# Regrouping the edge pipeline of the three GNN layers: eight gather slots per block, the partial last block padded to a full one, and the index, one-hot and semaphore bookkeeping that follows

A Trainium2 kernel in raw Bass, reviewed for correctness before it was run.

## The reference

~~~python
import numpy as np
import jax
import jax.numpy as jnp
def _softmax(x, axis=-1):
    return jax.nn.softmax(x, axis=axis)
def _gelu(x):
    return jax.nn.gelu(x, approximate=True)
def _silu(x):
    return jax.nn.silu(x)
def _sigmoid(x):
    return jax.nn.sigmoid(x)
def _layernorm(x, axis=-1, eps=1e-05):
    m = jnp.mean(x, axis=axis, keepdims=True)
    v = jnp.var(x, axis=axis, keepdims=True)
    return (x - m) / jnp.sqrt(v + eps)
def _scatter_add(tgt, idx, src, axis=0):
    return tgt.at[idx].add(src)
def _segment_sum(src, seg, n):
    return jax.ops.segment_sum(src, seg, n)
kernel_name = 'mk_gnn_resnorm_d2_gnn_r8_68098b'
def setup_inputs(seed: int=0):
    np.random.seed(seed)
    _w = jnp.asarray
    def _rec_inputs():
        import jax
        import jax.numpy as jnp
        _gk = jax.random.key(seed)
        x = -8.776e-05 + 1 * jax.random.normal(jax.random.fold_in(_gk, 1), (6250, 512), jnp.float32)
        src = jax.random.randint(jax.random.fold_in(_gk, 2), (100000,), 0, 6250, jnp.int32)
        dst = jnp.minimum((6250 * jax.random.uniform(jax.random.fold_in(_gk, 3), (100000,)) ** 2.0).astype(jnp.int32), 49999)
        _o = jnp.argsort(dst, stable=True)
        src = src[_o]
        dst = dst[_o]
        return (x, src, dst)
    x, src, dst = _rec_inputs()
    def _L0_gnn_setup():
        import jax, jax.numpy as jnp
        import numpy as np
        def _gcn_conv(x, edge_index, W, b):
            N = x.shape[0]
            loops = jnp.arange(N, dtype=edge_index.dtype)
            src = jnp.concatenate([edge_index[0], loops])
            dst = jnp.concatenate([edge_index[1], loops])
            deg = jax.ops.segment_sum(jnp.ones_like(dst, dtype=x.dtype), dst, num_segments=N)
            dinv = jnp.where(deg > 0, jax.lax.rsqrt(deg), 0.0)
            norm = dinv[src] * dinv[dst]
            xw = x @ W
            msgs = norm[:, None] * xw[src]
            out = jax.ops.segment_sum(msgs, dst, num_segments=N)
            return out + b
        key = jax.random.key(seed)
        ks = jax.random.split(key, 8)
        N, E = (1250, 20000)
        IN, OUT, TC = (512, 512, 256)
        x = jax.random.normal(ks[0], (N, IN), dtype=jnp.float32)
        t_emb = jax.random.normal(ks[1], (TC,), dtype=jnp.float32)
        edge_index = jax.random.randint(ks[2], (2, E), 0, N, dtype=jnp.int64)
        W = jax.random.normal(ks[3], (IN, OUT), dtype=jnp.float32) / np.sqrt(IN)
        b = jnp.zeros((OUT,), dtype=jnp.float32)
        Wt = jax.random.normal(ks[4], (TC, OUT), dtype=jnp.float32) / np.sqrt(TC)
        bt = jnp.zeros((OUT,), dtype=jnp.float32)
        return {'x': x, 't_emb': t_emb, 'edge_index': edge_index, 'W': W, 'b': b, 'Wt': Wt, 'bt': bt}
    _L0_gnn_all = _L0_gnn_setup()
    _L0_gnn_in = {k: v for k, v in _L0_gnn_all.items() if k in ('t_emb', 'W', 'b', 'Wt', 'bt')}
    del _L0_gnn_all
    def _L1_gnn_setup():
        import jax, jax.numpy as jnp
        import numpy as np
        N_NODES = 6250
        N_EDGES = 100000
        D_IN = 512
        D_OUT = 512
        def sage_conv(x, src, dst, Wl, Wr, b, num_nodes):
            msg = x[src]
            summed = jax.ops.segment_sum(msg, dst, num_segments=num_nodes)
            cnt = jax.ops.segment_sum(jnp.ones((src.shape[0],), dtype=x.dtype), dst, num_segments=num_nodes)
            mean = summed / jnp.maximum(cnt, 1.0)[:, None]
            return mean @ Wl.T + x @ Wr.T + b
        key = jax.random.key(seed)
        ks = jax.random.split(key, 8)
        s = 1.0 / np.sqrt(D_IN)
        x = jax.random.normal(ks[0], (N_NODES, D_IN), dtype=jnp.float32)
        edge_index = jax.random.randint(ks[1], (2, N_EDGES), 0, N_NODES, dtype=jnp.int64)
        Wl1 = jax.random.normal(ks[2], (D_OUT, D_IN), dtype=jnp.float32) * s
        Wr1 = jax.random.normal(ks[3], (D_OUT, D_IN), dtype=jnp.float32) * s
        b1 = jnp.zeros((D_OUT,), dtype=jnp.float32)
        Wl2 = jax.random.normal(ks[4], (D_IN, D_OUT), dtype=jnp.float32) * s
        Wr2 = jax.random.normal(ks[5], (D_IN, D_OUT), dtype=jnp.float32) * s
        b2 = jnp.zeros((D_IN,), dtype=jnp.float32)
        return {'x': x, 'edge_index': edge_index, 'Wl1': Wl1, 'Wr1': Wr1, 'b1': b1, 'Wl2': Wl2, 'Wr2': Wr2, 'b2': b2}
    _L1_gnn_all = _L1_gnn_setup()
    _L1_gnn_in = {k: v for k, v in _L1_gnn_all.items() if k in ('Wl1', 'Wr1', 'b1', 'Wl2', 'Wr2', 'b2')}
    del _L1_gnn_all
    return {'x': x, 'src': src, 'dst': dst, 'L0_gnn_t_emb': _L0_gnn_in['t_emb'], 'L0_gnn_W': _L0_gnn_in['W'], 'L0_gnn_b': _L0_gnn_in['b'], 'L0_gnn_Wt': _L0_gnn_in['Wt'], 'L0_gnn_bt': _L0_gnn_in['bt'], 'L1_gnn_Wl1': _L1_gnn_in['Wl1'], 'L1_gnn_Wr1': _L1_gnn_in['Wr1'], 'L1_gnn_b1': _L1_gnn_in['b1'], 'L1_gnn_Wl2': _L1_gnn_in['Wl2'], 'L1_gnn_Wr2': _L1_gnn_in['Wr2'], 'L1_gnn_b2': _L1_gnn_in['b2']}
def reference(x, src, dst, L0_gnn_t_emb, L0_gnn_W, L0_gnn_b, L0_gnn_Wt, L0_gnn_bt, L1_gnn_Wl1, L1_gnn_Wr1, L1_gnn_b1, L1_gnn_Wl2, L1_gnn_Wr2, L1_gnn_b2):
    import jax
    import jax.numpy as jnp
    def _L0_gnn_ref(x, t_emb, edge_index, W, b, Wt, bt):
        import jax, jax.numpy as jnp
        import numpy as np
        def _gcn_conv(x, edge_index, W, b):
            N = x.shape[0]
            loops = jnp.arange(N, dtype=edge_index.dtype)
            src = jnp.concatenate([edge_index[0], loops])
            dst = jnp.concatenate([edge_index[1], loops])
            deg = jax.ops.segment_sum(jnp.ones_like(dst, dtype=x.dtype), dst, num_segments=N)
            dinv = jnp.where(deg > 0, jax.lax.rsqrt(deg), 0.0)
            norm = dinv[src] * dinv[dst]
            xw = x @ W
            msgs = norm[:, None] * xw[src]
            out = jax.ops.segment_sum(msgs, dst, num_segments=N)
            return out + b
        h = _gcn_conv(x, edge_index, W, b)
        time_emb = t_emb @ Wt + bt
        return h + time_emb
    def _L1_gnn_ref(x, edge_index, Wl1, Wr1, b1, Wl2, Wr2, b2):
        import jax, jax.numpy as jnp
        import numpy as np
        N_NODES = 6250
        N_EDGES = 100000
        D_IN = 512
        D_OUT = 512
        def sage_conv(x, src, dst, Wl, Wr, b, num_nodes):
            msg = x[src]
            summed = jax.ops.segment_sum(msg, dst, num_segments=num_nodes)
            cnt = jax.ops.segment_sum(jnp.ones((src.shape[0],), dtype=x.dtype), dst, num_segments=num_nodes)
            mean = summed / jnp.maximum(cnt, 1.0)[:, None]
            return mean @ Wl.T + x @ Wr.T + b
        src, dst = (edge_index[0], edge_index[1])
        n = x.shape[0]
        h = sage_conv(x, src, dst, Wl1, Wr1, b1, n)
        h = jax.nn.relu(h)
        return sage_conv(h, src, dst, Wl2, Wr2, b2, n)
    edge_index = jnp.stack([src, dst])
    x = _layernorm(x + _L0_gnn_ref(x, L0_gnn_t_emb, edge_index, L0_gnn_W, L0_gnn_b, L0_gnn_Wt, L0_gnn_bt), axis=-1)
    x = _layernorm(x + _L1_gnn_ref(x, edge_index, L1_gnn_Wl1, L1_gnn_Wr1, L1_gnn_b1, L1_gnn_Wl2, L1_gnn_Wr2, L1_gnn_b2), axis=-1)
    return x
_drawn_inputs = setup_inputs
def setup_inputs(seed=0):
    import zlib
    import numpy as np
    out = dict(_drawn_inputs(seed))
    spreads = {'L0_gnn_b': (0.0, 0.1),
     'L0_gnn_bt': (0.0, 0.1),
     'L1_gnn_b1': (0.0, 0.1),
     'L1_gnn_b2': (0.0, 0.1)}
    factors = {}
    for name, (base, spread) in spreads.items():
        noise = np.random.default_rng([zlib.crc32(name.encode()), seed]).standard_normal(out[name].shape)
        drawn = base * np.exp(spread * noise) if base else spread * noise
        out[name] = jnp.asarray(drawn.astype(out[name].dtype))
    for name, factor in factors.items():
        out[name] = (out[name] * factor).astype(out[name].dtype)
    return out
~~~

## The kernel before

This version passed the check below.

Parts that the change does not touch are left out, as marked.

~~~python
import concourse.bass as bass
from concourse import mybir
from contextlib import ExitStack
def gnn_resnorm(nc, x, src, dst, t_emb, w0, b0, wt, bt, wl1t, wr1t, b1, wl2t, wr2t, b2, out):
    fp32, bf16 = mybir.dt.float32, mybir.dt.bfloat16
    i32, i16 = mybir.dt.int32, mybir.dt.int16
    ALU, ACT = mybir.AluOpType, mybir.ActivationFunctionType
    N, D = x.shape
    E = src.shape[0]
    P = 128
    T = -(-N // P)
    TAIL = N - (T - 1) * P
    KD = D // P
    KE = t_emb.shape[0] // P
    EPS = 1e-5
    H = P // 2
    WT = 2 * T
    WIN_BITS = 127
    assert WT + 1 <= WIN_BITS
    CH = 2
    GROUP = CH * P
    SLOTS = 10
    HR = 5
    REAL = -(-E // GROUP)
    NG = REAL + 1
    NBLK = REAL // SLOTS
    TAIL_GROUP = NBLK * SLOTS
    assert REAL == TAIL_GROUP + 1 and NBLK % 2 == 1
    NC = NG * CH
    QC = 7
    CQ = NC // QC
    NW = TAIL_GROUP // HR
    SB = -(-NG // P)
    PR = 2
    SORT_GAP = 6500
    HID = 2
    LAG = 3
    FIN_AT, DEV_AT, NORM_AT = 3, 4, 6
    NL = 3
    ROUND_HALVES = 60
    assert ROUND_HALVES < NW
    EC = -(-E // P)
    TWOS = [(t, min(2, T // 7 - t % (T // 7))) for t in range(T) if t % (T // 7) % 2 == 0]
    PAIRS = len(TWOS) // 7
    assert len(TWOS) == 7 * PAIRS
    HB = 34
    EPAD = NG * GROUP
    NB, BT = 7, T // 7
    assert EC % HB == 0 and NB * BT == T and EC // HB % 2 == 1
    assert CQ * QC == NC and CQ <= P and EPAD > P * EC
    ctx = ExitStack()
    with ctx:
        def sb(name, shape, dt, scope=ctx):
            return scope.enter_context(nc.sbuf_tensor(name, shape, dt))
        def pb(name, shape, dt):
            return ctx.enter_context(nc.psum_tensor(name, shape, dt))
        def sem(name):
            return ctx.enter_context(nc.semaphore(name))
        src_rows = nc.dram_tensor("src_rows", [NG, GROUP], i32, kind="Internal").ap()
        dst_rows = nc.dram_tensor("dst_rows", [NG, GROUP], i32, kind="Internal").ap()
        table0 = nc.dram_tensor("table0", [T * P, D], fp32, kind="Internal").ap()
        rows32 = [nc.dram_tensor(f"rows32_{n}", [(T + 3) * P, D], fp32, kind="Internal").ap() for n in range(1, NL)]
        tables = [table0] + rows32
        X = sb("X", [P, T, D], fp32)
        idx_tab = sb("idx_tab", [P, (NBLK + 1) * SLOTS * CH], fp32)
        dst_tab = sb("dst_tab", [P, NC], i16)
        dst_end = sb("dst_end", [P, CH], fp32)
        win_base = sb("win_base", [P, WT + 1], fp32)
        ended = sb("ended", [1, 1 + NG], i32)
        halves = sb("halves", [1, 2 + NW], i32)
        end_at = sb("end_at", [1, WT], i32)
        dst_rel = sb("dst_rel", [P, (NBLK + 1) * SLOTS * CH], bf16)
        rooted = sb("rooted", [1, 2 + NW], i32)
        b_all = sb("b_all", [P, D], fp32)
        ones = sb("ones", [P, P], fp32)
# ... lines 76 to 84 left out
        unsorted = sb("unsorted", [1, 8], i32)
        idx_ring = sb("idx_ring", [P, 2 * SLOTS * CH], i32)
        early = ExitStack()
        dst_nat = sb("dst_nat", [P, EC], i32, early)
# ... lines 89 to 92 left out
        iota_lo = sb("iota_lo", [P, P, HB], bf16, early)
        oh_lo = sb("oh_lo", [P, 2, P, HB], bf16, early)
        oh_hi = sb("oh_hi", [P, 2, T, HB], bf16, early)
        dst_next = sb("dst_next", [P, EC], i32, early)
        own_win_i = sb("own_win_i", [P, EC], i32, early)
        next_win_i = sb("next_win_i", [P, EC], i32, early)
        own_win = sb("own_win", [P, EC], bf16, early)
        next_win = sb("next_win", [P, EC], bf16, early)
        falls = sb("falls", [P, EC], bf16, early)
        fall_sum = sb("fall_sum", [P, 1], fp32, early)
        hpad = sb("hpad", [1, EPAD - E], i32, early)
        early.close()
        mid = ExitStack()
        dst_f = sb("dst_f", [P, NC], fp32, mid)
        ended_f = sb("ended_f", [P, SB * P], fp32, mid)
        assert 4 * (NC + SB * P) <= 4 * SLOTS * CH * H + 4 * CH * H
        stage = sb("stage", [P, 2, BT, D], fp32, mid)
        cnt = sb("cnt", [P, T], fp32, mid)
        n_w = sb("n_w", [P, T, 2], fp32, mid)
        end_w = sb("end_w", [P, WT], fp32, mid)
        grp_f = sb("grp_f", [P, 2, WT], fp32, mid)
        grp_i = sb("grp_i", [P, 2, WT], i32, mid)
        grp_s = sb("grp_s", [P, 2, WT], i32, mid)
        end_g = sb("end_g", [P, WT], fp32, mid)
        iota_w = sb("iota_w", [P, WT + 1], fp32, mid)
        iota_s = sb("iota_s", [P, SB], fp32, mid)
        pick = sb("pick", [P, SB + 2, WT], fp32, mid)
        ended_s = sb("ended_s", [P, SB], fp32, mid)
        ended_h = sb("ended_h", [P, 1], fp32, mid)
        ended_t = sb("ended_t", [P, 1], fp32, mid)
        rooted_w = sb("rooted_w", [P, 2], fp32, mid)
# ... lines 124 to 133 left out
        mid.close()
        oh = sb("oh", [P, SLOTS, CH, H], fp32)
        oh_next = sb("oh_next", [P, CH, H], fp32)
        W = sb("W", [P, 2, KD, D], fp32)
        selfbuf = sb("selfbuf", [P, D], fp32)
# ... lines 139 to 158 left out
        sort.close()
        raw = sb("raw", [P, SLOTS, CH, D], fp32)
        sum_ps = pb("sum_ps", [P, D], fp32)
        aggT_ps = pb("aggT_ps", [P, D], fp32)
# ... lines 163 to 168 left out
        names = """edges_copied pad_made dst_loaded x_loaded consts_made oh_ready oh_used hist_done deg_made
            total_ps rows_loaded rows_cast src_ps dst_ps tabs_made loads_done bias_ps b0_made b0_all_ps bias_made x_biased ended_made
            staged_act staged_dve stage_stored0 stage_stored1 zero_stored wl_loaded wr_loaded chain oh_made
            self_loaded sum_ready half_taken agg_ready aggT_done aggT_ready prod_ready prod_read next_made next_used
            own_added selfT_done selfT_ready root_ready root_added root_taken
            mean_ready squares_made rstd_ready norm_ready x_stored h_stored h_ready x_reloaded idx_copied
            out_stored ended_ps ended_copied base_ps rel_made b_loaded end_copied b2_added slot_claimed x_tail_zero""".split()
        names += """order_read order_ps order_known sort_loaded sort_consts sort_oh_made sort_ranked sort_placed
            sort_counted sort_scattered sort_taken sort_read sort_made sort_done""".split()
        S = {n: sem(n) for n in names}
        slot_full = [sem(f"slot_full{n}") for n in range(SLOTS)]
        slot_read = [sem(f"slot_read{n}") for n in range(SLOTS)]
        block = ctx.enter_context(nc.Block())
        X2 = X[:, :, :].rearrange("p t d -> p (t d)")
        def tile_of_x(t1):
            return X2[:, bass.ds(t1 * D - D, D)]
        def fills(n, L):
            return L * (NBLK + (n == 0))
        def free_again(n, L, uses):
            return L * (NBLK + (n in (0, SLOTS - 1))) + 1 + uses
        def own_loads(L):
            return (0, 0, T + 2, 2 * T + 5)[L]
        def column(per_node, t1):
            return per_node[:, bass.ds(t1 - 1, 1)]
        def product(L, t1):
            return prod_ps[:, bass.ds(((t1 + T * L) % PR) * D, D)]
        def hidden(t1):
            return hbuf[:, :, :].rearrange("p b d -> p (b d)")[:, bass.ds((t1 % HID) * D, D)]
        def ended_before(which, g, groups):
            return nc.values_load_multi_w_load_instructions(
                ended[0:1, bass.ds(g, groups + 1)], engines=[which], min_val=0, max_val=WT,
                skip_runtime_bounds_check_because="a count of the windows, made by a sum of as many comparisons")[1]
        def halves_before(which, b):
            return nc.values_load_multi_w_load_instructions(
                halves[0:1, bass.ds(b * (SLOTS // HR), SLOTS // HR + 1)], engines=[which], min_val=0, max_val=WT,
                skip_runtime_bounds_check_because="a count of the windows, made by a sum of as many comparisons")[1]
        def last_half(which):
            return nc.values_load_multi_w_load_instructions(
                halves[0:1, NW:NW + 2], engines=[which], min_val=0, max_val=WT,
                skip_runtime_bounds_check_because="a count of the windows, made by a sum of as many comparisons")[1]
        def rooted_before(which, b):
            return nc.values_load_multi_w_load_instructions(
                rooted[0:1, bass.ds(b * (SLOTS // HR), SLOTS // HR + 1)], engines=[which], min_val=0, max_val=T + 1,
                skip_runtime_bounds_check_because="held between 0 and T + 1 when it is made")[1]
        def tile_at(w1, lag):
            return nc.s_assert_within(((w1 + 1) >> 1) - (lag + 1) // 2, 1, T, skip_runtime_bounds_check_because="the first windows are left out")
        def each(eng, first, end, part, most=WT):
            with eng.If(end > first):
                with eng.Fori(first & WIN_BITS, end) as w:
                    part(nc.s_assert_within(w + 1, 1, most, skip_runtime_bounds_check_because="a window or tile of the graph"))
                eng.nop()
        def load_columns(eng, buf, skip):
            for p0, p1 in ((0, P // 16 * 14), (P // 16 * 14, P - 1)):
                eng.dma_start(buf[p0:p1, :], dst[p0 * EC + skip:p1 * EC + skip].rearrange("(p c) -> p c", c=EC)
# ... lines 223 to 229 left out
        def _(sp):
# ... lines 231 to 254 left out
            sp.wait_ge(S["order_known"], 1)
            with sp.If(sp.value_load(unsorted[0:1, 0:1], min_val=0, max_val=EPAD) > 0):
                for rows, buf in ((src_rows, sort_src), (dst_rows, sort_dst)):
                    flat = rows.rearrange("g e -> (g e)")
# ... lines 259 to 281 left out
            for n, (first, many) in enumerate(TWOS):
                b, k = first // BT, first % BT
                sp.wait_ge(S["staged_act"], n + 1)
                sp.wait_ge(S["staged_dve"], first + many - n - 1)
                sp.dma_start(table0[first * P:(first + many) * P, :].rearrange("(t p) d -> p t d", p=P),
                             stage[:, b % 2, k:k + many, :]).then_inc(stored[b % 2], 16)
            sp.wait_ge(S["tabs_made"], 2)
            sp.wait_ge(S["b0_made"], 1)
# ... lines 290 to 305 left out
            load_weights(0, wl2t, "wl_loaded")
            with sp.Fori(0, T - 1) as t:
                t1 = nc.s_assert_within(t + 1, 1, T - 1, skip_runtime_bounds_check_because="not the last tile")
                sp.wait_ge(S["norm_ready"], t1 + T)
                sp.dma_start(out[bass.ds(t1 * P - P, P), :], tile_of_x(t1)).then_inc(S["out_stored"], 16)
# ... lines 311 to 314 left out
        def _(pool):
# ... lines 316 to 321 left out
            nc.gpsimd.memset(ended[0:1, 0:1], 0)
            nc.gpsimd.memset(halves[0:1, 0:1], 0)
            nc.gpsimd.memset(dst_rel[:, NC:(NBLK + 1) * SLOTS * CH], -1.0)
            nc.gpsimd.memset(rooted[0:1, 0:1], 0)
            nc.gpsimd.memset(idx_tab[:, NC:(NBLK + 1) * SLOTS * CH], 0.0)
            nc.gpsimd.iota(win_base[:, :], [[H, WT + 1]], base=0, channel_multiplier=0,
                           allow_small_or_imprecise_dtypes=True)
            nc.gpsimd.memset(eps[:, :], EPS)
            nc.gpsimd.memset(ident[:, :], 0.0)
            nc.gpsimd.iota(iota_row[:, :], [[1, P]], base=0, channel_multiplier=0,
                           allow_small_or_imprecise_dtypes=True).then_inc(S["consts_made"], 1)
            pool.wait_ge(S["consts_made"], 1)
            nc.gpsimd.affine_select(out=ident[:, :], in_=ident[:, :], compare_op=ALU.not_equal, fill=1.0, base=0,
                                    pattern=[[-1, P]], channel_multiplier=1).then_inc(S["consts_made"], 1)
            pool.wait_ge(S["hist_done"], 1)
            nc.gpsimd.iota(iota_w[:, :], [[1, WT + 1]], base=0, channel_multiplier=0,
                           allow_small_or_imprecise_dtypes=True)
            nc.gpsimd.iota(iota_s[:, :], [[P, SB]], base=0, channel_multiplier=1,
                           allow_small_or_imprecise_dtypes=True).then_inc(S["consts_made"], 1)
            pool.wait_ge(S["order_known"], 1)
            with pool.If(pool.value_load(unsorted[0:1, 0:1], min_val=0, max_val=EPAD) > 0):
                nc.gpsimd.affine_select(out=before[:, :], in_=ones[:, :], compare_op=ALU.is_gt, fill=0.0, base=0,
                                        pattern=[[1, P]], channel_multiplier=-1)
                nc.gpsimd.affine_select(out=not_before[:, :], in_=ones[:, :], compare_op=ALU.is_ge, fill=0.0, base=0,
                                        pattern=[[-1, P]], channel_multiplier=1).then_inc(S["sort_consts"], 1)
                last_edge = pool.to_reg(E - 1)
                with pool.Fori(0, EC) as c:
                    pool.wait_ge(S["sort_placed"], c + 1)
                    for k, rows in enumerate((src_rows, dst_rows)):
                        pool.sem_inc(S["sort_taken"], 1)
                        nc.gpsimd.indirect_dma_start(
                            out=rows.rearrange("g (e a) -> (g e) a", a=1),
                            out_offset=bass.IndirectOffsetOnAxis(ap=place_i[:, 0:1], axis=0),
                            in_=edge_val[:, k:k + 1], in_offset=None,
                            bounds_check=last_edge, oob_is_err=False).then_inc(S["sort_scattered"], 16)
                pool.wait_ge(S["sort_done"], 2)
            pool.nop()
            pool.wait_ge(S["zero_stored"], 16 * 6)
            for L in range(NL):
                if L == 0:
                    pool.wait_ge(S["stage_stored0"], 16 * 4 * PAIRS)
                    pool.wait_ge(S["stage_stored1"], 16 * 3 * PAIRS)
                elif L == 1:
                    pool.wait_ge(S["x_stored"], 16 * T)
                else:
                    pool.wait_ge(S["h_stored"], 16 * (T + HID + LAG))
                def gather(blk, half, groups):
                    pool.wait_ge(S["idx_copied"], blk + ((NBLK + 1) * L + 1))
                    for n in range(groups):
                        pool.wait_ge(slot_read[n], blk + free_again(n, L, 0))
                        pool.sem_inc(S["slot_claimed"], 1)
                        for j in range(CH):
                            at = (half * SLOTS + n) * CH + j
                            nc.gpsimd.indirect_dma_start(
                                out=raw[:, n, j, :], out_offset=None, in_=tables[L][:, :],
                                in_offset=bass.IndirectOffsetOnAxis(ap=idx_ring[:, at:at + 1], axis=0),
                            ).then_inc(slot_full[n], 16)
                with pool.Fori(0, NBLK - 1, 2) as blk:
                    gather(blk, 0, SLOTS)
                    gather(blk + 1, 1, SLOTS)
                gather(NBLK - 1, 0, SLOTS)
                gather(NBLK, 1, 1)
        @block.vector
        def _(dve):
            v = nc.vector
            count = [0]
            def link(ins):
                count[0] += 1
                ins.then_inc(S["chain"], 1)
                dve.wait_ge(S["chain"], count[0])
            dve.sem_inc(S["prod_read"], PR + LAG)
            dve.sem_inc(S["root_added"], 1 + LAG)
            dve.sem_inc(S["x_biased"], LAG)
            dve.sem_inc(S["mean_ready"], LAG)
            dve.sem_inc(S["rstd_ready"], LAG)
            dve.wait_ge(S["dst_loaded"], 16 * 8)
            v.tensor_scalar(dst_hi_i[:, :], dst_nat[:, :], 7, None, ALU.arith_shift_right)
# ... lines 399 to 410 left out
            v.tensor_copy(unsorted[0:1, 0:1], aggT_ps[0:1, 0:1]).then_inc(S["order_known"], 1)
            def one_hots(b, half):
                dve.wait_ge(S["oh_used"], b + 1)
                lo_b = dst_lo[:, bass.ds(b * HB, HB)].unsqueeze(1).to_broadcast([P, P, HB])
                hi_b = dst_hi[:, bass.ds(b * HB, HB)].unsqueeze(1).to_broadcast([P, T, HB])
                v.tensor_tensor(oh_lo[:, half, :, :], iota_lo[:, :, :], lo_b, ALU.is_equal)
                v.tensor_tensor(oh_hi[:, half, :, :], iota_lo[:, 0:T, :], hi_b,
                                ALU.is_equal).then_inc(S["oh_ready"], 1)
            with dve.Fori(0, EC // HB - 1, 2) as b:
                one_hots(b, 0)
                one_hots(b + 1, 1)
# ... lines 422 to 438 left out
            dve.wait_ge(S["order_known"], 1)
            with dve.If(dve.value_load(unsorted[0:1, 0:1], min_val=0, max_val=EPAD) > 0):
                dve.wait_ge(S["sort_loaded"], 32)
                dve.wait_ge(S["sort_consts"], 1)
# ... lines 443 to 500 left out
            def tile_end_counts():
# ... lines 502 to 504 left out
                v.tensor_copy(halves[0:1, 1:2 + NW], aggT_ps[0:1, P:P + 1 + NW])
                v.tensor_copy(ended_f[0:1, :], hist_ps[0:1, 0:SB * P]).then_inc(S["ended_copied"], 1)
            def column_numbers():
                dve.wait_ge(S["tabs_made"], 2)
# ... lines 509 to 578 left out
            def norm(L, t1):
                ends = L // 2 * T
                dve.wait_ge(S["root_taken"], t1 + (ends + LAG))
                v.reciprocal(column(root, t1), column(root, t1)).then_inc(S["rstd_ready"], 1)
                dve.wait_ge(S["rstd_ready"], t1 + (ends + LAG))
                v.tensor_scalar(tile_of_x(t1), tile_of_x(t1), column(sums, t1), column(root, t1), ALU.add,
                                ALU.mult).then_inc(S["norm_ready"], 1)
            for L in range(NL):
                def window_end(w1):
                    g = dve.value_load(end_at[0:1, bass.ds(w1 - 1, 1)], min_val=0, max_val=REAL - 1)
                    dve.wait_ge(S["next_used"], w1 + WT * L)
                    v.tensor_copy(dst_end[:, :], dst_tab[:, bass.ds(g * CH, CH)]).then_inc(S["end_copied"], 1)
                    dve.wait_ge(S["end_copied"], w1 + WT * L)
                    for j in range(CH):
                        made = v.tensor_scalar(oh_next[:, j, :], iota_row[:, 0:H], win_base[:, bass.ds(w1, 1)],
                                               dst_end[:, j:j + 1], ALU.add, ALU.is_equal)
                    made.then_inc(S["next_made"], 1)
                    with dve.If((w1 & 1) > 0):
                        add_halves(L, w1, 0)
# ... lines 598 to 608 left out
                    dve.nop()
                def half_block(which, cols, read, times):
                    dve.wait_ge(read, times)
                    v.tensor_tensor(
                        oh[:, which * HR:(which + 1) * HR, :, :].rearrange("p n j e -> p (n j) e"),
                        iota_ps[:, 0:H].unsqueeze(1).to_broadcast([P, HR * CH, H]),
                        dst_rel[:, cols].unsqueeze(2).to_broadcast([P, HR * CH, H]),
                        ALU.is_equal).then_inc(S["oh_made"], 1)
                def groups(b):
                    ends = halves_before(mybir.EngineType.DVE, b)
                    if L > 0:
                        rounds = rooted_before(mybir.EngineType.DVE, b)
                    for half in range(2):
                        if L > 0:
                            each(dve, rounds[half], rounds[half + 1], lambda r: own_rows(L, r), T + 1)
                        each(dve, ends[half], ends[half + 1], window_end)
                        half_block(1 - half, bass.ds(b * (SLOTS * CH) + (half + 1) * HR * CH, HR * CH),
                                   slot_read[(SLOTS - 1, HR - 1)[half]], b + free_again((SLOTS - 1, HR - 1)[half], L, half))
                half_block(0, slice(0, HR * CH), slot_read[0], free_again(0, L, 0))
                if L == 0:
                    dve.wait_ge(S["b0_all_ps"], 1)
                    dve.wait_ge(S["stage_stored0"], 16 * 4 * PAIRS)
                    dve.wait_ge(S["stage_stored1"], 16 * 3 * PAIRS)
                if L == 1:
                    dve.wait_ge(S["x_stored"], 16 * T)
                elif L == 2:
                    dve.wait_ge(S["x_reloaded"], 16 * T)
                if L > 0:
                    dve.wait_ge(S["b_loaded"], 16 * L)
                with dve.Fori(0, NBLK) as b:
                    groups(b)
                ends = last_half(mybir.EngineType.DVE)
                each(dve, ends[0], ends[1], window_end)
                if L == 1:
                    finish(L, T - 1)
                    finish(L, T)
                else:
                    norm(L, T - 2)
                    finish(L, T - 1)
                    norm(L, T - 1)
                    finish(L, T)
                    norm(L, T)
        @block.scalar
        def _(act):
            a = nc.scalar
            act.sem_inc(S["h_stored"], 16 * (HID + LAG))
            act.sem_inc(S["aggT_ready"], LAG)
            act.sem_inc(S["squares_made"], LAG)
# ... lines 657 to 664 left out
            def edge_tables():
                act.wait_ge(S["src_ps"], 1)
                a.activation(idx_tab[:, 0:4 * CQ], tmp_ps[0][:, 0:4 * CQ], ACT.Copy)
                a.activation(idx_tab[:, 4 * CQ:NC], tmp_ps[1][:, 0:NC - 4 * CQ], ACT.Copy).then_inc(S["tabs_made"], 1)
                act.wait_ge(S["dst_ps"], 1)
                a.activation(dst_f[:, 0:4 * CQ], tmp_ps[2][:, 0:4 * CQ], ACT.Copy)
                a.activation(dst_f[:, 4 * CQ:NC], tmp_ps[3][:, 0:NC - 4 * CQ], ACT.Copy).then_inc(S["tabs_made"], 1)
            for n, (first, many) in enumerate(TWOS):
                b = first // BT
                if b >= 2 and first % BT == 0:
                    act.wait_ge((S["stage_stored0"], S["stage_stored1"])[b % 2], 16 * PAIRS * (b // 2))
                a.activation(stage[:, b % 2, first % BT, :], X[:, first, :], ACT.Copy,
# ... lines 677 to 679 left out
            act.wait_ge(S["tabs_made"], 1)
            def next_indices(to_half, of_block):
                a.activation(idx_ring[:, bass.ds(to_half * (SLOTS * CH), SLOTS * CH)],
                             idx_tab[:, bass.ds(of_block * (SLOTS * CH), SLOTS * CH)],
                             ACT.Copy).then_inc(S["idx_copied"], 1)
            for blk in range(2):
                next_indices(blk, blk)
            act.wait_ge(S["tabs_made"], 2)
            act.wait_ge(S["b0_made"], 1)
# ... lines 689 to 693 left out
            def take_own(L):
                act.wait_ge(S["selfT_done"], (T + 2) * (L - 1) + 1)
                a.activation(selfT[:, :], selfT_ps[:, :], ACT.Copy).then_inc(S["selfT_ready"], 1)
            def window_end(L, w1):
                act.wait_ge(S["sum_ready"], w1 + WT * L)
                a.activation(half_sum[:, :], sum_ps[H:P, :], ACT.Copy).then_inc(S["half_taken"], 1)
# ... lines 700 to 709 left out
            def deviation(L, t1):
                ends = L // 2 * T
                act.wait_ge(S["mean_ready"], t1 + (ends + LAG))
                a.activation(junk[:, :], tile_of_x(t1), ACT.Square, bias=column(sums, t1),
                             accum_out=column(sqsum, t1)).then_inc(S["squares_made"], 1)
                act.wait_ge(S["squares_made"], t1 + (ends + LAG))
                a.activation(column(root, t1), column(sqsum, t1), ACT.Sqrt, scale=1.0 / D,
                             bias=eps[:, 0:1]).then_inc(S["root_taken"], 1)
# ... lines 718 to 721 left out
            for L in range(NL):
                if L == 1:
                    act.wait_ge(S["x_stored"], 16 * T)
                elif L == 2:
                    act.wait_ge(S["h_stored"], 16 * (T + HID + LAG))
                if L > 0:
                    act.dma_start(selfbuf[:, :], rows32[L - 1][P:2 * P, :]).then_inc(S["self_loaded"], 16)
                def groups(b):
                    ends = halves_before(mybir.EngineType.Activation, b)
                    if L > 0:
                        rounds = rooted_before(mybir.EngineType.Activation, b)
                    for half in range(2):
                        if L > 0:
                            each(act, rounds[half], rounds[half + 1], lambda r: own_rows(L, r), T + 1)
                        each(act, ends[half], ends[half + 1], lambda w1: window_end(L, w1))
                    act.wait_ge(slot_full[SLOTS - 1], b * (16 * CH) + 16 * CH * (fills(SLOTS - 1, L) + 1))
                    next_indices(b % 2, (b + 2) % (NBLK + 1))
                with act.Fori(0, NBLK) as b:
                    groups(b)
                ends = last_half(mybir.EngineType.Activation)
                each(act, ends[0], ends[1], lambda w1: window_end(L, w1))
                act.wait_ge(slot_read[0], free_again(0, L + 1, 0))
                next_indices(NBLK % 2, 1)
                if L == 1:
                    act.wait_ge(S["root_ready"], T + 2)
                    act.dma_start(W[:, 1, :, :], wr2t.rearrange("(k p) d -> p k d", p=P)).then_inc(S["wr_loaded"], 16)
                    act.wait_ge(S["root_added"], T + 1 + LAG)
                    act.dma_start(b_all[:, :], b2.rearrange("(a d) -> a d", a=1).to_broadcast([P, D])
                                  ).then_inc(S["b_loaded"], 16)
                    act.wait_ge(S["h_stored"], 16 * (1 + HID + LAG))
                    act.wait_ge(S["self_loaded"], 16 * own_loads(2))
                    act.dma_start(selfbuf[:, :], rows32[1][0:P, :]).then_inc(S["self_loaded"], 16)
                    rectify(L, T - 1)
                    rectify(L, T)
                    take_own(2)
                else:
                    deviation(L, T - 1)
                    deviation(L, T)
# ... lines 760 to 763 left out
        def _(pe):
            mm = nc.tensor.matmul
            def clear(bank, cols):
                return mm(bank[:, 0:cols], zeros[:, :], zeros[:, 0:1].to_broadcast([P, cols]), start=True, stop=False,
                          skip_group_check=True)
            pe.sem_inc(S["oh_used"], 2)
            pe.sem_inc(S["aggT_done"], 1)
            pe.sem_inc(S["root_ready"], 1)
            for n in range(SLOTS - 1):
                pe.sem_inc(slot_read[n], 1)
            pe.sem_inc(S["next_used"], 1)
            pe.sem_inc(S["prod_ready"], LAG)
# ... lines 776 to 778 left out
            clear(hist_ps, T)
            def count(b, half):
                pe.wait_ge(S["oh_ready"], b + 1)
                for c in range(HB):
                    last = mm(hist_ps[:, 0:T], oh_lo[:, half, :, c], oh_hi[:, half, :, c], start=False, stop=False,
                              skip_group_check=True)
                last.then_inc(S["oh_used"], 1)
            with pe.Fori(0, EC // HB - 1, 2) as b:
                count(b, 0)
                count(b + 1, 1)
            count(EC // HB - 1, 0)
            mm(hist_ps[:, 0:T], zeros[:, :], zeros[:, 0:T], start=False, stop=True,
               skip_group_check=True).then_inc(S["hist_done"], 1)
# ... lines 792 to 795 left out
            pe.wait_ge(S["order_known"], 1)
            with pe.If(pe.value_load(unsorted[0:1, 0:1], min_val=0, max_val=EPAD) > 0):
                clear(aggT_ps, WT)
                with pe.Fori(0, EC) as c:
                    pe.wait_ge(S["sort_oh_made"], c + 1)
                    mm(aggT_ps[:, 0:WT], before[:, :], sort_oh[:, :], start=False, stop=True,
# ... lines 802 to 817 left out
            pe.wait_ge(S["ended_copied"], 1)
            mm(hist_ps[:, 0:SB * P], ones[0:1, :], ended_f[0:1, :], start=True, stop=True).then_inc(S["base_ps"], 1)
            pe.wait_ge(S["rows_cast"], 1)
            for rows, banks, done in ((src_f, tmp_ps[0:2], "src_ps"), (drow_f, tmp_ps[2:4], "dst_ps")):
# ... lines 822 to 825 left out
            pe.wait_ge(S["tabs_made"], 2)
            def window_end(L, n, w1):
                win = w1 + WT * L
                with pe.If((w1 & 1) > 0):
# ... lines 830 to 845 left out
            def transpose_sum(L, t1):
# ... lines 847 to 850 left out
                last.then_inc(S["aggT_done"], 1)
            def weigh(L, t1, half):
                if half == 0:
                    pe.wait_ge(S["wl_loaded"], 16 * (L + 1))
# ... lines 855 to 859 left out
                if half == 1:
                    last.then_inc(S["prod_ready"], 1)
            def add_chunk(of, n, j, fresh):
                return mm(sum_ps[j * H:(j + 1) * H, :], of[:, j, :], raw[:, n, j, :], start=fresh, stop=False,
                          skip_group_check=True)
            def after_sums():
                return mm(sum_ps[:, 0:1], zeros[:, :], zeros[:, 0:1], start=False, stop=False, skip_group_check=True)
            def by_weights(out_ps, xT, n, done):
                for k in range(KD):
# ... lines 869 to 883 left out
            for L in range(NL):
                if L == 0:
                    pe.wait_ge(S["b0_made"], 1)
                else:
# ... lines 888 to 892 left out
                    else:
                        pe.wait_ge(S["self_loaded"], (own_loads(2) + 1) * 16)
                        transpose_own(selfbuf)
                def groups(b):
                    ends = ended_before(mybir.EngineType.PE, b * SLOTS, SLOTS)
                    if L > 0:
                        rounds = rooted_before(mybir.EngineType.PE, b)
                    for n in range(SLOTS):
                        if L > 0 and n % HR == 0:
                            each(pe, rounds[n // HR], rounds[n // HR + 1], lambda r: own_rows(L, r), T + 1)
                        group(b, n, ends[n], ends[n + 1])
                def group(b, n, first, end):
                    if n % HR == 0:
                        pe.wait_ge(S["oh_made"], b * (SLOTS // HR) + ((NW + 1) * L + n // HR + 1))
                    pe.wait_ge(slot_full[n], b * (16 * CH) + 16 * CH * (fills(n, L) + 1))
                    with pe.If(end > first):
                        add_chunk(oh[:, n, :, :], n, 0, False).then_inc(slot_read[(n - 1) % SLOTS], 1)
                        add_chunk(oh[:, n, :, :], n, 1, False).then_inc(S["sum_ready"], 1)
                        with pe.Fori(first & WIN_BITS, end) as w:
                            with pe.If(w > first):
                                after_sums().then_inc(S["sum_ready"], 1)
                            pe.nop()
                            window_end(L, n, nc.s_assert_within(
                                w + 1, 1, WT, skip_runtime_bounds_check_because="a window of the graph"))
                    with pe.Else():
                        add_chunk(oh[:, n, :, :], n, 0, False).then_inc(slot_read[(n - 1) % SLOTS], 1)
                        add_chunk(oh[:, n, :, :], n, 1, False)
                    pe.nop()
                with pe.Fori(0, NBLK) as b:
                    groups(b)
                ends = ended_before(mybir.EngineType.PE, TAIL_GROUP, 1)
                group(NBLK, 0, ends[0], ends[1])
                after_sums().then_inc(slot_read[0], 1)
                weigh(L, T, 0)
                weigh(L, T, 1)
_INS = ['x', 'src', 'dst', 'L0_gnn_t_emb', 'L0_gnn_W', 'L0_gnn_b', 'L0_gnn_Wt', 'L0_gnn_bt', 'L1_gnn_Wl1', 'L1_gnn_Wr1',
        'L1_gnn_b1', 'L1_gnn_Wl2', 'L1_gnn_Wr2', 'L1_gnn_b2']
_TRANSPOSED = ('L1_gnn_Wl1', 'L1_gnn_Wr1', 'L1_gnn_Wl2', 'L1_gnn_Wr2')
def build(nc, arrays):
    args = [nc.dram_tensor(f"in_{n}", arrays[f"in_{n}"].shape, mybir.dt.from_np(arrays[f"in_{n}"].dtype),
                           kind="ExternalInput").ap() for n in _INS]
    out = nc.dram_tensor("out_0", arrays["in_x"].shape, mybir.dt.float32, kind="ExternalOutput").ap()
    gnn_resnorm(nc, *args, out)
def kernel(**inputs):
    import numpy as np
    import concourse.bacc as bacc
    from concourse.bass_utils import run_bass_kernel_spmd
    nc = bacc.Bacc("TRN2", target_bir_lowering=False, num_devices=1)
# ... lines 941 to 944 left out
    build(nc, arrays)
    return run_bass_kernel_spmd(nc, [arrays], core_ids=[0]).results[0]["out_0"]
~~~

## The change

The 391 real edge groups are padded to 392, so that they divide into 49 full blocks of eight slots. The separate tail group at the end of each layer then disappears from every engine. The index ring's two halves alternate across layer boundaries, so each layer starts on half `L % 2`, and the last two index copies of a layer already fetch blocks 0 and 1 for the next. The smaller ring of gathered rows and one-hots also frees SBUF.

~~~diff
--- before.py
+++ after.py
@@ -18,19 +18,19 @@
     WIN_BITS = 127
     assert WT + 1 <= WIN_BITS
     CH = 2
     GROUP = CH * P
-    SLOTS = 10
-    HR = 5
+    SLOTS = 8
+    HR = 4
     REAL = -(-E // GROUP)
-    NG = REAL + 1
-    NBLK = REAL // SLOTS
-    TAIL_GROUP = NBLK * SLOTS
-    assert REAL == TAIL_GROUP + 1 and NBLK % 2 == 1
+    NBLK = -(-REAL // SLOTS)
+    NG = NBLK * SLOTS
+    assert NBLK % 2 == 1
     NC = NG * CH
     QC = 7
     CQ = NC // QC
-    NW = TAIL_GROUP // HR
+    NW = NG // HR
+    assert NW < P
     SB = -(-NG // P)
     PR = 2
     SORT_GAP = 6500
     HID = 2
@@ -104,9 +104,9 @@
         early.close()
         mid = ExitStack()
         dst_f = sb("dst_f", [P, NC], fp32, mid)
         ended_f = sb("ended_f", [P, SB * P], fp32, mid)
-        assert 4 * (NC + SB * P) <= 4 * SLOTS * CH * H + 4 * CH * H
+        assert 4 * NC <= 4 * SLOTS * CH * H
         stage = sb("stage", [P, 2, BT, D], fp32, mid)
         cnt = sb("cnt", [P, T], fp32, mid)
         n_w = sb("n_w", [P, T, 2], fp32, mid)
         end_w = sb("end_w", [P, WT], fp32, mid)
@@ -182,11 +182,11 @@
         X2 = X[:, :, :].rearrange("p t d -> p (t d)")
         def tile_of_x(t1):
             return X2[:, bass.ds(t1 * D - D, D)]
         def fills(n, L):
-            return L * (NBLK + (n == 0))
+            return L * NBLK
         def free_again(n, L, uses):
-            return L * (NBLK + (n in (0, SLOTS - 1))) + 1 + uses
+            return L * (NBLK + (n == SLOTS - 1)) + 1 + uses
         def own_loads(L):
             return (0, 0, T + 2, 2 * T + 5)[L]
         def column(per_node, t1):
             return per_node[:, bass.ds(t1 - 1, 1)]
@@ -200,12 +200,8 @@
                 skip_runtime_bounds_check_because="a count of the windows, made by a sum of as many comparisons")[1]
         def halves_before(which, b):
             return nc.values_load_multi_w_load_instructions(
                 halves[0:1, bass.ds(b * (SLOTS // HR), SLOTS // HR + 1)], engines=[which], min_val=0, max_val=WT,
-                skip_runtime_bounds_check_because="a count of the windows, made by a sum of as many comparisons")[1]
-        def last_half(which):
-            return nc.values_load_multi_w_load_instructions(
-                halves[0:1, NW:NW + 2], engines=[which], min_val=0, max_val=WT,
                 skip_runtime_bounds_check_because="a count of the windows, made by a sum of as many comparisons")[1]
         def rooted_before(which, b):
             return nc.values_load_multi_w_load_instructions(
                 rooted[0:1, bass.ds(b * (SLOTS // HR), SLOTS // HR + 1)], engines=[which], min_val=0, max_val=T + 1,
@@ -364,11 +360,11 @@
                 elif L == 1:
                     pool.wait_ge(S["x_stored"], 16 * T)
                 else:
                     pool.wait_ge(S["h_stored"], 16 * (T + HID + LAG))
-                def gather(blk, half, groups):
-                    pool.wait_ge(S["idx_copied"], blk + ((NBLK + 1) * L + 1))
-                    for n in range(groups):
+                def gather(blk, half):
+                    pool.wait_ge(S["idx_copied"], blk + (NBLK * L + 1))
+                    for n in range(SLOTS):
                         pool.wait_ge(slot_read[n], blk + free_again(n, L, 0))
                         pool.sem_inc(S["slot_claimed"], 1)
                         for j in range(CH):
                             at = (half * SLOTS + n) * CH + j
@@ -376,12 +372,11 @@
                                 out=raw[:, n, j, :], out_offset=None, in_=tables[L][:, :],
                                 in_offset=bass.IndirectOffsetOnAxis(ap=idx_ring[:, at:at + 1], axis=0),
                             ).then_inc(slot_full[n], 16)
                 with pool.Fori(0, NBLK - 1, 2) as blk:
-                    gather(blk, 0, SLOTS)
-                    gather(blk + 1, 1, SLOTS)
-                gather(NBLK - 1, 0, SLOTS)
-                gather(NBLK, 1, 1)
+                    gather(blk, L % 2)
+                    gather(blk + 1, 1 - L % 2)
+                gather(NBLK - 1, L % 2)
         @block.vector
         def _(dve):
             v = nc.vector
             count = [0]
@@ -623,9 +618,9 @@
                             each(dve, rounds[half], rounds[half + 1], lambda r: own_rows(L, r), T + 1)
                         each(dve, ends[half], ends[half + 1], window_end)
                         half_block(1 - half, bass.ds(b * (SLOTS * CH) + (half + 1) * HR * CH, HR * CH),
                                    slot_read[(SLOTS - 1, HR - 1)[half]], b + free_again((SLOTS - 1, HR - 1)[half], L, half))
-                half_block(0, slice(0, HR * CH), slot_read[0], free_again(0, L, 0))
+                half_block(0, slice(0, HR * CH), slot_read[HR - 1], free_again(HR - 1, L, 0))
                 if L == 0:
                     dve.wait_ge(S["b0_all_ps"], 1)
                     dve.wait_ge(S["stage_stored0"], 16 * 4 * PAIRS)
                     dve.wait_ge(S["stage_stored1"], 16 * 3 * PAIRS)
@@ -636,10 +631,8 @@
                 if L > 0:
                     dve.wait_ge(S["b_loaded"], 16 * L)
                 with dve.Fori(0, NBLK) as b:
                     groups(b)
-                ends = last_half(mybir.EngineType.DVE)
-                each(dve, ends[0], ends[1], window_end)
                 if L == 1:
                     finish(L, T - 1)
                     finish(L, T)
                 else:
@@ -734,15 +727,11 @@
                         if L > 0:
                             each(act, rounds[half], rounds[half + 1], lambda r: own_rows(L, r), T + 1)
                         each(act, ends[half], ends[half + 1], lambda w1: window_end(L, w1))
                     act.wait_ge(slot_full[SLOTS - 1], b * (16 * CH) + 16 * CH * (fills(SLOTS - 1, L) + 1))
-                    next_indices(b % 2, (b + 2) % (NBLK + 1))
+                    next_indices((b + L) % 2, (b + 2) % NBLK)
                 with act.Fori(0, NBLK) as b:
                     groups(b)
-                ends = last_half(mybir.EngineType.Activation)
-                each(act, ends[0], ends[1], lambda w1: window_end(L, w1))
-                act.wait_ge(slot_read[0], free_again(0, L + 1, 0))
-                next_indices(NBLK % 2, 1)
                 if L == 1:
                     act.wait_ge(S["root_ready"], T + 2)
                     act.dma_start(W[:, 1, :, :], wr2t.rearrange("(k p) d -> p k d", p=P)).then_inc(S["wr_loaded"], 16)
                     act.wait_ge(S["root_added"], T + 1 + LAG)
@@ -919,11 +908,9 @@
                         add_chunk(oh[:, n, :, :], n, 1, False)
                     pe.nop()
                 with pe.Fori(0, NBLK) as b:
                     groups(b)
-                ends = ended_before(mybir.EngineType.PE, TAIL_GROUP, 1)
-                group(NBLK, 0, ends[0], ends[1])
-                after_sums().then_inc(slot_read[0], 1)
+                after_sums().then_inc(slot_read[SLOTS - 1], 1)
                 weigh(L, T, 0)
                 weigh(L, T, 1)
 _INS = ['x', 'src', 'dst', 'L0_gnn_t_emb', 'L0_gnn_W', 'L0_gnn_b', 'L0_gnn_Wt', 'L0_gnn_bt', 'L1_gnn_Wl1', 'L1_gnn_Wr1',
         'L1_gnn_b1', 'L1_gnn_Wl2', 'L1_gnn_Wr2', 'L1_gnn_b2']
~~~

## The check

The check is the build for the chip, then a run in the instruction-level simulator with its race detector on. The run must end, and the outputs must be finite and agree with the reference within bounds. The ways it can end:

A. it passes
B. a data race: two accesses to the same memory (SBUF, PSUM or DRAM) that nothing orders, a PSUM bank conflict among them
C. a semaphore race: a wait that different increments can meet, or an increment or clear that is not ordered with a wait and can change what the wait sees
D. deadlock or hang: instructions wait on each other for ever, whether the build finds the cycle, the simulator stops, or the run times out
E. NaN or inf turns up in an output or on the way
F. wrong values: finite, but they differ from the reference by more than the check allows
G. a read of memory that was never written or still holds another tile's data, or an access out of bounds
H. the build refuses the kernel: no space, an operand or instruction that the hardware rules do not allow, or a check of the builder such as low-precision accumulation
I. the chip stops the program with an error

## The review, before the run

**Sizes.** E = 100000 gives REAL = 391, NBLK = 49 (odd), NG = 392, NC = 784, CQ = 112 and NW = 98. `idx_tab` and `dst_rel` keep 50·16 = 800 columns. The furthest half-block read is 48·16+16 = 784 to 792, inside the -1 padding. `halves` and `rooted` have 100 entries and the loop reads up to index 98. `ended` is read up to 392 of 393. The copy `aggT_ps[0:1, P:P + 1 + NW]` takes 99 columns, within one 128-wide transpose.

**SBUF aliasing, the riskiest edit.** The weakened assert matters.
- `dst_f` takes bytes 0–3136 of the reused region and `ended_f` takes 3136–5184.
- `oh` now ends at 4096 and `oh_next` at 4608. W therefore starts inside `ended_f`, which did not happen before.
- The last reader of `ended_f` is PE's `mm(hist_ps[:, 0:SB * P], ones[0:1, :], ended_f[0:1, :]...)`.
- PE issues the `src_ps` and `dst_ps` work after it, and ACT raises `tabs_made` to 2 only after `dst_ps`.
- SP waits `tabs_made` 2 and `b0_made` after its stage stores. W also lies over `stage`, so its load cannot come earlier. The overlap is ordered.
- `dst_f` is read by DVE after `tabs_made`, so it must stay under `oh`: 3136 ≤ 4096 holds.
- `raw` starts 1024 bytes lower. Its first gathers wait for both stage stores and for `idx_copied`, which follows the edge tables.

**idx_ring and idx_copied.**
- Two copies come first, then 49 per layer. Block k of layer L waits for k+49L+1.
- In layer 0, b=47 writes block 0 to half 1 and b=48 writes block 1 to half 0.
- Layer 1 gathers block 0 from half `L % 2` = 1. Layer 2 is back on half 0.

**slot_full.** Each slot is filled 49 times per layer at 32 counts. `fills` = 49L matches the waits on PE and ACT.

**slot_read.**
- Slots 0–6 start at 1 and gain 49 per layer, so Pool's wait of blk+49L+1 is exact.
- Slot 7 starts at 0 and gains 49 from group(b,0) plus one from `after_sums()`, 50 per layer. Its wait is blk+50L+1.
- At layer 1, block 0, that is 51, met by layer 1's group(0,0). This group needs only slot 0 and the pre-loop one-hots, so there is no cycle.

**oh and oh_made.**
- Each layer makes 1+98 = 99 half blocks, and PE's base is (NW+1)·L = 99L. Its last use is 99L+98.
- The 99th, from padding columns, is never consumed. It waits for `slot_read[3]` ≥ 49L+50, after group(48,3).
- The next layer's pre-loop half block waits for the same count. That leaves two writes to `oh[:, 0:4]` with no reader between them. Both are on the in-order Vector engine with `norm` or `finish` between, and PE's next wait covers both.

**Padding group 391.**
- All windows end by group 390, so PE takes the Else branch with first = end = 98.
- The old kernel already read `idx_tab` and `dst_rel` columns 782–783, so they are written.
- Group 390 already gathers 96 padding edges, so a padding source index should be valid.
- Relative to window 98 the padding gives the same match as in group 390's `oh_next`. It adds nothing new to the carried sum.

**Windows and rounds.** DVE and ACT cover the last windows as `halves[97]` to `halves[98]`, and 98 counts every window. ROUND_HALVES = 60 < 98. If the hidden formula ramps by half index, own rows finish by group 240, further ahead of the windows than before. The order of rounds, windows and half blocks is the same on PE, DVE and ACT.

**Numerics.** The real edges keep their grouping and order, and the extra terms are zero times finite rows.

**Least trust.** The W/`ended_f` overlap, because the weight-load lines are not shown. After it, the unread write of `oh[:, 0:4]` at a layer's end.

A 81%, B 7%, C 2%, D 3%, E 1%, F 3%, G 1%, H 2%, I 0%.

Forecast: A.

## The result

The version failed with a data race.

~~~text
RaceCondition: Single-core race (core 0)
WRITE(oh) without proper synchronization with prior op WRITE(oh) which is DVE instruction #1489, but this WRITE is only synchronized with DVE instructions through #1488.
Prior Instruction I-1893 : DVE TensorTensor out=[dt.float32@oh_set:[[1024, 128], [1, 512]]] in=[dt.float32@iota_ps_set:[[512, 128], [0, 8], [1, 64]], dt.bfloat16@dst_rel_set:R[DVE_tmp_1898][[800, 128], [1, 8], [0, 64]]] op=AluOpType.is_equal  update:S[oh_made]++1
Current Instruction I-1909 : DVE TensorTensor wait:S[slot_read3]>=99 out=[dt.float32@oh_set:[[1024, 128], [1, 512]]] in=[dt.float32@iota_ps_set:[[512, 128], [0, 8], [1, 64]], dt.bfloat16@dst_rel_set:[[800, 128], [1, 8], [0, 64]]] op=AluOpType.is_equal  update:S[oh_made]++1
~~~

## The repair

A later version passed the same check. Against the failing version:

~~~diff
--- before.py
+++ after.py
@@ -611,22 +611,22 @@
                         ALU.is_equal).then_inc(S["oh_made"], 1)
                 def groups(b):
                     ends = halves_before(mybir.EngineType.DVE, b)
                     if L > 0:
                         rounds = rooted_before(mybir.EngineType.DVE, b)
                     for half in range(2):
                         if L > 0:
                             each(dve, rounds[half], rounds[half + 1], lambda r: own_rows(L, r), T + 1)
                         each(dve, ends[half], ends[half + 1], window_end)
-                        half_block(1 - half, bass.ds(b * (SLOTS * CH) + (half + 1) * HR * CH, HR * CH),
+                        half_block(1 - half, bass.ds((b + half) % NBLK * (SLOTS * CH) + (1 - half) * HR * CH, HR * CH),
                                    slot_read[(SLOTS - 1, HR - 1)[half]], b + free_again((SLOTS - 1, HR - 1)[half], L, half))
-                half_block(0, slice(0, HR * CH), slot_read[HR - 1], free_again(HR - 1, L, 0))
                 if L == 0:
+                    half_block(0, slice(0, HR * CH), slot_read[HR - 1], free_again(HR - 1, L, 0))
                     dve.wait_ge(S["b0_all_ps"], 1)
                     dve.wait_ge(S["stage_stored0"], 16 * 4 * PAIRS)
                     dve.wait_ge(S["stage_stored1"], 16 * 3 * PAIRS)
                 if L == 1:
                     dve.wait_ge(S["x_stored"], 16 * T)
                 elif L == 2:
                     dve.wait_ge(S["x_reloaded"], 16 * T)
                 if L > 0:
                     dve.wait_ge(S["b_loaded"], 16 * L)
@@ -886,19 +886,19 @@
                     ends = ended_before(mybir.EngineType.PE, b * SLOTS, SLOTS)
                     if L > 0:
                         rounds = rooted_before(mybir.EngineType.PE, b)
                     for n in range(SLOTS):
                         if L > 0 and n % HR == 0:
                             each(pe, rounds[n // HR], rounds[n // HR + 1], lambda r: own_rows(L, r), T + 1)
                         group(b, n, ends[n], ends[n + 1])
                 def group(b, n, first, end):
                     if n % HR == 0:
-                        pe.wait_ge(S["oh_made"], b * (SLOTS // HR) + ((NW + 1) * L + n // HR + 1))
+                        pe.wait_ge(S["oh_made"], b * (SLOTS // HR) + (NW * L + n // HR + 1))
                     pe.wait_ge(slot_full[n], b * (16 * CH) + 16 * CH * (fills(n, L) + 1))
                     with pe.If(end > first):
                         add_chunk(oh[:, n, :, :], n, 0, False).then_inc(slot_read[(n - 1) % SLOTS], 1)
                         add_chunk(oh[:, n, :, :], n, 1, False).then_inc(S["sum_ready"], 1)
                         with pe.Fori(first & WIN_BITS, end) as w:
                             with pe.If(w > first):
                                 after_sums().then_inc(S["sum_ready"], 1)
                             pe.nop()
                             window_end(L, n, nc.s_assert_within(
~~~

## Which parts matter

Each of these was run through the same check:

- only the part of the repair at lines 620 to 624 (from `half_block(1 - half, bass.ds(b * (SLOTS * CH) + (half + 1) * HR * CH, `) of the failing version: deadlocked ("DeadlockException: Deadlock detected! / simulate(): machine quiescent with 6 timeline(s) still parked — deadlock: /   core 0 I-2725: parked on SemWait { wait: SyncWait { sync_type: semaphore, id: 142, ant_name: Some("selfT_done"), wait_mode: sem_ge_reg, wait_value: None, wait_reg: Some("Activation_tmp_2722") }, receive_overhead_ns: 8 }")
- only the part of the repair at lines 895 to 895 (from `pe.wait_ge(S["oh_made"], b * (SLOTS // HR) + ((NW + 1) * L + n // HR +`) of the failing version: failed with a data race ("RaceCondition: Single-core race (core 0) / WRITE(oh) without proper synchronization with prior op READ(oh) which is PE instruction #2799, but this WRITE is only synchronized with PE instructions through #2791. / Prior Instruction I-4743 :  PE Matmult out=[dt.float32@sum_ps_set:[[512, 64], [1, 512]]] in=[dt.float32@raw_set+4096:[[8192, 128], [1, 512]], dt.float32@oh_set+512:[[1024, 128], [1, 64]]] start_tensor_calc=False stop_tensor_calc=False tile_size=(128, 64) tile_position=(0, 0)  update:S[slot_read3]++1")

## Why

The fault is a half block of one-hots that no engine reads any more, followed by a second write of the same bytes.

**The two writes.** In `groups(b)`, the `half = 1` call writes `oh[:, 0:4]` for the next block. In the last block, b = 48, its columns start at 48·16 + 16 = 784, which is padding. Its wait is `slot_read[3]` ≥ b + `free_again(3, L, 1)` = 48 + 49L + 2 = 49L + 50. The next layer opens with `half_block(0, slice(0, HR * CH), slot_read[HR - 1], free_again(HR - 1, L, 0))`. For layer L+1 that waits for 49(L+1) + 1 = 49L + 50, the same value, and it writes the same four slots.

The message names this pair. The current instruction reads `dst_rel` at a fixed offset and waits for `slot_read3` ≥ 99, so it is layer 2's opening half block (49·2 + 1). The prior instruction reads `dst_rel` at a register offset, so it comes from the loop. By the count it is layer 1's last half block, whose wait is also 49 + 50 = 99.

**Why nothing orders them.** The count 99 is reached when PE completes its first matmul on slot 4 of layer 1's last block. At that point PE has waited only for the 98 half blocks that it consumes in that layer, not the 99th. So the wait tells DVE nothing about #1489, and the checker does not take program order on the Vector engine as ordering.

The kernel before had a reader between the two writes. `group(NBLK, 0, ...)` waited for the last half block and read its slot 0, then `after_sums().then_inc(slot_read[0], 1)` released the next layer's first write. Dropping the tail group removed that link.

The same pair exists between layers 0 and 1, both at 50. There the `norm` calls between the writes wait on DVE's own `rstd_ready`, which would order them. That agrees with the report naming the later boundary, where only `finish` runs between the writes.

**The repair.** The column start becomes `(b + half) % NBLK * (SLOTS * CH) + (1 - half) * HR * CH`. For half 0 it is unchanged. For half 1 of the last block it wraps to block 0, so the 99th half block becomes the next layer's first. The opening call then runs only for L = 0. Every later write of `oh[:, 0:4]` now has a PE reader before it. Layers now make 98 each after the single opening one, so PE's base becomes `NW * L`: layer 1's first wait is 99, already made. This cures the fault, because the redundant write is gone.

**Both hunks are needed.**
- **DVE hunk alone.** In layer 1, PE's first group waits for `oh_made` ≥ 100 before the matmul that raises `slot_read[7]` to 51. Only 99 exist. DVE's next half block waits for `slot_read[7]` ≥ 51 before it makes the 100th. That is a cycle. The parked ACT wait on `selfT_done` is one of six; its line is not printed, and it fits as a consequence.
- **PE hunk alone.** DVE still makes 99 per layer, so PE's waits are met one half block early in layer 1 and two in layer 2. PE can read slots 4 to 7 before DVE rewrites them. The reported read is `oh_set+512`, which is slot 4. The gap from #2791 to #2799 is eight PE instructions, which fits four groups of two matmuls: DVE's write of slots 4 to 7 waits for slot 0's first matmul.

The index ring, `fills`, the gather changes and the smaller SBUF region have nothing to do with it, since the passing version keeps them.

The evidence does not settle what `finish` waits for, or whether a DVE wait on the last `oh_made` before the opening call would also pass (not run).

## On a chip

Harm on a chip is not shown: both writes come from the Vector engine, and PE's next wait on `oh_made` (199 in layer 2) is met only after both. The Trainium skill's page "VectorE: DVE Perf Modes" says that same-engine order does not make a read after a write safe, but it measures no pair of writes, so it does not prove this pair harmless either.

## The review in hindsight

The review found the exact pair: "That leaves two writes to `oh[:, 0:4]` with no reader between them." It had the right counts, then closed the suspicion with "Both are on the in-order Vector engine with `norm` or `finish` between, and PE's next wait covers both." It chose A and left B at 7%.

Two assumptions in that sentence went unchecked. Program order on one engine was taken as ordering, although the kernel itself waits on its own DVE work: `link` increments `chain` and waits for it, and `window_end` waits for its own `end_copied`. PE's next wait comes after both writes, so it cannot order the second behind the first.

`norm` and `finish` were also treated alike. `norm` prints a wait on DVE's own `rstd_ready`. The `L == 1` branch calls only `finish`, whose body is left out, so that boundary had no printed line to close it. An open item of this kind deserved much more weight.

The other findings, the `W`/`ended_f` overlap among them, fit the passing repair.

## What to carry to other kernels

When a tail stage is removed from a ring, list each producer's last write and ask who still reads it. A write whose reader has gone also loses any ordering of the next write to those bytes that ran through that reader. Two writes of the same bytes from the Vector engine need a wait or an explicit drain that covers the first; program order did not satisfy the race detector here. If the number of items made per round changes, change the consumer's base count with it: either half of this repair alone deadlocked or raced.
